# Start-up fill of the query-weight halves moved from Pool to ScalarE, and late context-value products spread through the first two token steps on PE and VectorE

A Trainium2 kernel in raw Bass, reviewed for correctness before it was run.

## The reference

~~~python
import numpy as np
import jax
import jax.numpy as jnp
def _softmax(x, axis=-1):
    return jax.nn.softmax(x, axis=axis)
def _gelu(x):
    return jax.nn.gelu(x, approximate=True)
def _silu(x):
    return jax.nn.silu(x)
def _sigmoid(x):
    return jax.nn.sigmoid(x)
def _layernorm(x, axis=-1, eps=1e-05):
    m = jnp.mean(x, axis=axis, keepdims=True)
    v = jnp.var(x, axis=axis, keepdims=True)
    return (x - m) / jnp.sqrt(v + eps)
def _scatter_add(tgt, idx, src, axis=0):
    return tgt.at[idx].add(src)
def _segment_sum(src, seg, n):
    return jax.ops.segment_sum(src, seg, n)
kernel_name = 'mk_xattn_ffn_d1_seqx_r4_61b588'
def setup_inputs(seed: int=0):
    np.random.seed(seed)
    _w = jnp.asarray
    def _rec_inputs():
        import jax
        import jax.numpy as jnp
        _rk = jax.random.key(seed)
        x = 0.0002279 + 0.9999 * jax.random.normal(jax.random.fold_in(_rk, 1), (4, 1024, 256), jnp.float32)
        _lenS = 1024 - jax.random.randint(jax.random.fold_in(_rk, 7), (4,), 0, max(1, 1024 // 4) + 1, jnp.int32)
        _lenS2 = 77 - jax.random.randint(jax.random.fold_in(_rk, 8), (4,), 0, max(1, 77 // 4) + 1, jnp.int32)
        _ctx_1024P = jax.random.normal(jax.random.fold_in(_rk, 11), (4, 16, 256), jnp.float32)
        _ctx_1024c = jax.random.dirichlet(jax.random.fold_in(_rk, 511), 0.3 * jnp.ones((16,), jnp.float32), (4, 77))
        _ctx_1024t = jnp.einsum('bsk,bkd->bsd', _ctx_1024c, _ctx_1024P)
        _ctx_1024t = _ctx_1024t * jax.lax.rsqrt(jnp.mean(jnp.square(_ctx_1024t)) + 1e-12) * 0.953939
        ctx_1024 = -0.000392918 + 0.999932 * (_ctx_1024t + 0.3 * jax.random.normal(jax.random.fold_in(_rk, 611), (4, 77, 256), jnp.float32))
        fside_Bx16_0 = 0.119436 + 0.907674 * jax.random.normal(jax.random.fold_in(_rk, 12), (4, 16), jnp.float32)
        return (x, ctx_1024, fside_Bx16_0)
    x, ctx_1024, fside_Bx16_0 = _rec_inputs()
    def _L0_xattn_setup():
        import jax, jax.numpy as jnp
        import numpy as np
        DIM = 256
        HEADS = 16
        DIM_HEAD = 64
        INNER = HEADS * DIM_HEAD
        EPS = 1e-05
        def layernorm(x, w, b):
            mu = jnp.mean(x, axis=-1, keepdims=True)
            var = jnp.mean(jnp.square(x - mu), axis=-1, keepdims=True)
            return (x - mu) * jax.lax.rsqrt(var + EPS) * w + b
        key = jax.random.key(seed)
        ks = jax.random.split(key, 9)
        b, n1, n2 = (4, 1024, 64)
        x = jax.random.normal(ks[0], (b, n1, DIM), dtype=jnp.float32)
        latents = jax.random.normal(ks[1], (b, n2, DIM), dtype=jnp.float32)
        shift = jax.random.normal(ks[2], (b, HEADS), dtype=jnp.float32)
        scale = jax.random.normal(ks[3], (b, HEADS), dtype=jnp.float32)
        s = 1.0 / np.sqrt(DIM)
        Wq = jax.random.normal(ks[4], (DIM, INNER), dtype=jnp.float32) * s
        Wkv = jax.random.normal(ks[5], (DIM, 2 * INNER), dtype=jnp.float32) * s
        Wout = jax.random.normal(ks[6], (INNER, DIM), dtype=jnp.float32) * (1.0 / np.sqrt(INNER))
        ln1_w = jnp.ones((DIM,), jnp.float32)
        ln1_b = jnp.zeros((DIM,), jnp.float32)
        ln2_w = jnp.ones((DIM,), jnp.float32)
        ln2_b = jnp.zeros((DIM,), jnp.float32)
        return {'x': x, 'latents': latents, 'shift': shift, 'scale': scale, 'ln1_w': ln1_w, 'ln1_b': ln1_b, 'ln2_w': ln2_w, 'ln2_b': ln2_b, 'Wq': Wq, 'Wkv': Wkv, 'Wout': Wout}
    _L0_xattn_all = _L0_xattn_setup()
    _L0_xattn_in = {k: v for k, v in _L0_xattn_all.items() if k in ('ln1_w', 'ln1_b', 'ln2_w', 'ln2_b', 'Wq', 'Wkv', 'Wout')}
    del _L0_xattn_all
    def _L0_ffn_setup():
        import jax, jax.numpy as jnp
        import numpy as np
        NUM_EXPERTS_TOTAL = 9
        TOP_K = 2
        key = jax.random.key(seed)
        k0, k1, k2, k3, k4 = jax.random.split(key, 5)
        B, S, H, I = (2, 512, 256, 704)
        E = NUM_EXPERTS_TOTAL
        x = jax.random.normal(k0, (B, S, H), dtype=jnp.float32)
        Wr = jax.random.normal(k1, (H, E), dtype=jnp.float32) * 0.02
        Wg = jax.random.normal(k2, (E, H, I), dtype=jnp.float32) * 0.02
        Wu = jax.random.normal(k3, (E, H, I), dtype=jnp.float32) * 0.02
        Wd = jax.random.normal(k4, (E, I, H), dtype=jnp.float32) * 0.02
        return {'x': x, 'Wr': Wr, 'Wg': Wg, 'Wu': Wu, 'Wd': Wd}
    _L0_ffn_all = _L0_ffn_setup()
    _L0_ffn_in = {k: v for k, v in _L0_ffn_all.items() if k in ('Wr', 'Wg', 'Wu', 'Wd')}
    del _L0_ffn_all
    return {'x': x, 'ctx_1024': ctx_1024, 'fside_Bx16_0': fside_Bx16_0, 'L0_xattn_ln1_w': _L0_xattn_in['ln1_w'], 'L0_xattn_ln1_b': _L0_xattn_in['ln1_b'], 'L0_xattn_ln2_w': _L0_xattn_in['ln2_w'], 'L0_xattn_ln2_b': _L0_xattn_in['ln2_b'], 'L0_xattn_Wq': _L0_xattn_in['Wq'], 'L0_xattn_Wkv': _L0_xattn_in['Wkv'], 'L0_xattn_Wout': _L0_xattn_in['Wout'], 'L0_ffn_Wr': _L0_ffn_in['Wr'], 'L0_ffn_Wg': _L0_ffn_in['Wg'], 'L0_ffn_Wu': _L0_ffn_in['Wu'], 'L0_ffn_Wd': _L0_ffn_in['Wd']}
def reference(x, ctx_1024, fside_Bx16_0, L0_xattn_ln1_w, L0_xattn_ln1_b, L0_xattn_ln2_w, L0_xattn_ln2_b, L0_xattn_Wq, L0_xattn_Wkv, L0_xattn_Wout, L0_ffn_Wr, L0_ffn_Wg, L0_ffn_Wu, L0_ffn_Wd):
    import jax
    import jax.numpy as jnp
    def _L0_xattn_ref(x, latents, shift, scale, ln1_w, ln1_b, ln2_w, ln2_b, Wq, Wkv, Wout):
        import jax, jax.numpy as jnp
        import numpy as np
        DIM = 256
        HEADS = 16
        DIM_HEAD = 64
        INNER = HEADS * DIM_HEAD
        EPS = 1e-05
        def layernorm(x, w, b):
            mu = jnp.mean(x, axis=-1, keepdims=True)
            var = jnp.mean(jnp.square(x - mu), axis=-1, keepdims=True)
            return (x - mu) * jax.lax.rsqrt(var + EPS) * w + b
        b = x.shape[0]
        xn = layernorm(x, ln1_w, ln1_b)
        ln = layernorm(latents, ln2_w, ln2_b)
        q = ln @ Wq
        kv = xn @ Wkv
        k, v = jnp.split(kv, 2, axis=-1)
        q = q.reshape(b, -1, HEADS, DIM_HEAD)
        k = k.reshape(b, -1, HEADS, DIM_HEAD)
        v = v.reshape(b, -1, HEADS, DIM_HEAD)
        q = q * (1.0 + scale[:, None, :, None]) + shift[:, None, :, None]
        attn_scale = DIM_HEAD ** (-0.5)
        qk = jnp.einsum('bihd,bjhd->bhij', q.astype(jnp.float32), k.astype(jnp.float32)) * attn_scale
        attn = jax.nn.softmax(qk, axis=-1).astype(v.dtype)
        out = jnp.einsum('bhij,bjhd->bihd', attn, v)
        out = out.reshape(b, -1, INNER)
        return out @ Wout
    def _L0_ffn_ref(x, Wr, Wg, Wu, Wd):
        import jax, jax.numpy as jnp
        import numpy as np
        NUM_EXPERTS_TOTAL = 9
        TOP_K = 2
        B, S, H = x.shape
        E = NUM_EXPERTS_TOTAL
        T = B * S
        logits = jnp.einsum('bsh,he->bse', x, Wr)
        probs = jax.nn.softmax(logits, axis=-1)
        topk_w, topk_idx = jax.lax.top_k(probs, TOP_K)
        topk_w = topk_w / jnp.sum(topk_w, axis=-1, keepdims=True)
        xf = x.reshape(T, H)
        wf = topk_w.reshape(T, TOP_K)
        idxf = topk_idx.reshape(T, TOP_K)
        cw = jnp.zeros((T, E), dtype=x.dtype).at[jnp.arange(T)[:, None], idxf].add(wf)
        gate = jax.nn.silu(jnp.einsum('th,ehi->tei', xf, Wg))
        hidden = gate * jnp.einsum('th,ehi->tei', xf, Wu)
        out = jnp.einsum('tei,eih,te->th', hidden, Wd, cw)
        return out.reshape(B, S, H)
    x = x + _L0_xattn_ref(ctx_1024, _layernorm(x, axis=-1), fside_Bx16_0, fside_Bx16_0, L0_xattn_ln1_w, L0_xattn_ln1_b, L0_xattn_ln2_w, L0_xattn_ln2_b, L0_xattn_Wq, L0_xattn_Wkv, L0_xattn_Wout)
    x = x + _L0_ffn_ref(_layernorm(x, axis=-1), L0_ffn_Wr, L0_ffn_Wg, L0_ffn_Wu, L0_ffn_Wd)
    return x
_drawn_inputs = setup_inputs
def setup_inputs(seed=0):
    import zlib
    import numpy as np
    out = dict(_drawn_inputs(seed))
    spreads = {'L0_xattn_ln1_w': (1.0, 0.2),
     'L0_xattn_ln1_b': (0.0, 0.1),
     'L0_xattn_ln2_w': (1.0, 0.2),
     'L0_xattn_ln2_b': (0.0, 0.282)}
    factors = {'L0_ffn_Wr': 3.867, 'L0_ffn_Wg': 3.44, 'L0_ffn_Wu': 3.399, 'L0_ffn_Wd': 3.408}
    for name, (base, spread) in spreads.items():
        noise = np.random.default_rng([zlib.crc32(name.encode()), seed]).standard_normal(out[name].shape)
        drawn = base * np.exp(spread * noise) if base else spread * noise
        out[name] = jnp.asarray(drawn.astype(out[name].dtype))
    for name, factor in factors.items():
        out[name] = (out[name] * factor).astype(out[name].dtype)
    return out
~~~

## The kernel before

This version passed the check below.

Parts that the change does not touch are left out, as marked.

~~~python
import math
from contextlib import ExitStack
import concourse.bass as bass
from concourse import mybir
F32 = mybir.dt.float32
F32R = mybir.dt.float32r
F16 = mybir.dt.float16
I32 = mybir.dt.int32
U32 = mybir.dt.uint32
ALU = mybir.AluOpType
ACT = mybir.ActivationFunctionType
AX_X = mybir.AxisListType.X
P = 128
B, S, D = 4, 1024, 256
M, H, DH = 77, 16, 64
INNER = H * DH
E, FI = 9, 704
KT = D // P
T = B * S // P
TB = S // P
HK = H * M
EX = E + 1
HKE = HK + EX
DE = D + EX
KC = (HK + P - 1) // P
KLAST = HK - (KC - 1) * P
PAIRS = H // 2
BM = B * M
CR = (BM + P - 1) // P
EPS = 1e-5
QK_SCALE = float(DH) ** -0.5
BATCH_ROWS = [[(max(r * P, b * M) - r * P, min(r * P + P, b * M + M) - r * P, b)
               for b in range(B) if max(r * P, b * M) < min(r * P + P, b * M + M)] for r in range(CR)]
BATCH_PARTS = [[(i0, i1, b) for r0, r1, b in rows for i0, i1 in ((r0, r1 - (r1 - r0) % 16), (r1 - (r1 - r0) % 16, r1)) if i0 < i1]
               for rows in BATCH_ROWS]
KV_PIECES = [slice(n * INNER + i * INNER // 2, n * INNER + (i + 1) * INNER // 2) for i in range(2) for n in range(2)]
X_PARTS = [(0, TB), (TB, TB + 6), (TB + 6, 2 * TB), (2 * TB, 3 * TB), (3 * TB, T)]
STATS_DONE = 4
VALS_FROM = 4
STORE_HEADS = 4
STORE_BUFFERS = 4
MIX_AT = 4
LATE_VALS = 4
IDLE = (18, 12)
POOL_GAPS = 2
HEADS_IN_BANK = 512 // M
SCORE_BANKS = [(h, min(h + HEADS_IN_BANK, H)) for h in range(0, H, HEADS_IN_BANK)]
PT_GROUPS = [(c, min(c + 4, KC)) for c in range(0, KC, 4)]
NG = len(PT_GROUPS)
W = 256
WB = W // P
REGION = B * S + W
MAX_TILES = B * S // W
EARLY = 3
EARLY_ROWS = EARLY * W
EARLY_SEEN = 27
NP = 2 * B * S // W - EARLY
NS = 8
SINGLES_AFTER = (2, 5, 9, 12, 16, 19, 23, 26)
SEGS = 2 * E
assert EARLY_SEEN * 2 * P >= E * EARLY_ROWS
SPARE = 5 * W
ROWS = E * REGION + SPARE
GATE, TOKEN = D, D + 1
ROW = D + 2
FC = (FI + P - 1) // P
FHALF = FI - (FC - 1) * P
FULL = (FC - 1) * P
UNITS = FC // 2
GU = 2 * FI
GUCOLS = KT * GU
WCOLS = GUCOLS + FC * D
PIECES = [(n * FI, (n + 1) * FI) for n in range(2 * KT)] + [(GUCOLS, WCOLS - D), (WCOLS - D, WCOLS)]
assert FHALF * 2 == P and len(PIECES) == 2 * UNITS
UNIT_COLS = [[(2 * u * P, min(2 * u + 2, FC) * P), (FI + FHALF + 2 * u * P, min(FI + FHALF + (2 * u + 2) * P, GU))] for u in range(UNITS)]
WEIGHT_SLOTS = 3
NOTES = 3
TILES = [(WB, n - EARLY) for n in range(EARLY)]
# ... lines 79 to 82 left out
NT = len(TILES)
TILE_UNITS = [UNITS if blocks > 1 else 2 for blocks, _ in TILES]
UNITS_TO = [sum(TILE_UNITS[:t]) for t in range(NT + 1)]
SILUS_TO = [sum(UNITS if blocks > 1 else 1 for blocks, _ in TILES[:t]) for t in range(NT + 1)]
BLOCKS_TO = [sum(blocks for blocks, _ in TILES[:t]) for t in range(NT + 1)]
# ... lines 88 to 95 left out
def program(nc, x, ctx_rows, fside, ln1_w, ln1_b, ln2_w, ln2_b, wq, wkv, wout, wr, wg, wu, wd, wout_turned, out):
    valmat_dram = nc.dram_tensor("valmat_dram", (B, H, M, DE), F32).ap()
    expert_in = nc.dram_tensor("expert_in", (ROWS, ROW), F32).ap()
    with ExitStack() as ctx:
        def sem(name):
            return ctx.enter_context(nc.semaphore(name))
        def sb(name, shape, dt=F32, on=ctx):
            return on.enter_context(nc.sbuf_tensor(name, shape, dt))
        banks = ctx.enter_context(nc.psum_tensor("banks", [P, 8, 512], F32))
# ... lines 105 to 399 left out
        PREP_V = 0
        PREP_WQ = PREP_V + PAIRS
        PREP = PREP_WQ + PAIRS
        STORE_PAIRS = STORE_HEADS // 2
        STORES = H // STORE_HEADS * CR
        VALS = STORES * STORE_PAIRS
        SOON_STORES = STORES // CR * (CR - 1)
        SOON_VALS = SOON_STORES * STORE_PAIRS
        MATS = H * KT
        STATS_AT = 2 * TB
        X_OFF_AT = STATS_AT + 4
        LAST_BANKS = (3, 6, 7)
        TURN_AT = MATS - len(LAST_BANKS)
        VAL_LOAD = 2 * 16
        WEIGHT_LOADS = 3 * 16
# ... lines 415 to 443 left out
        VAL_CHUNKS = [(0, 3), (3, 6), (6, KC - 1), (KC - 1, KC)]
# ... lines 445 to 453 left out
        def val_banks(m):
            first = 2 * (m % 2) if m < SOON_VALS else 3 + 3 * (m % 2)
            return banks[:, first:first + 2, 0:DE]
        def late_vals(s):
            return range(SOON_VALS + s * LATE_VALS, min(SOON_VALS + (s + 1) * LATE_VALS, VALS))
        def result_bank(t, a):
# ... lines 460 to 464 left out
        def _(sp):
# ... lines 466 to 469 left out
            for i, v in enumerate((ln1_w, ln1_b, ln2_w, ln2_b)):
                sp.dma_start(ln_rows[i * KT:(i + 1) * KT, :], v.rearrange("(k p) -> k p", p=P)).then_inc(small_loaded, 16)
            sp.dma_start(side_row[:], fside.rearrange("b h -> (b h)").unsqueeze(0)).then_inc(small_loaded, 16)
            for i, cols in enumerate(KV_PIECES):
                sp.dma_start(wkv_sb[:, :, cols], wkv.rearrange("(k p) n -> p k n", p=P)[:, :, cols]
# ... lines 475 to 573 left out
            load_gate_up(most_expert, spare_wgt[:], early_gu_loaded)
            sp.wait_ge(scores_done, T * len(SCORE_BANKS))
            for i in range(4):
                sp.wait_ge(scattered[i], 32 * len(range(i, EARLY_SEEN, 4)))
            for t in range(2):
                load_tokens(t)
# ... lines 580 to 642 left out
        def _(pool):
            nc.gpsimd.memset(ident[:], 0.0).then_inc(consts_zero, 1)
            nc.gpsimd.memset(ones[:], 1.0).then_inc(consts_zero, 1)
            nc.gpsimd.memset(minus_half[:], -0.5).then_inc(consts_zero, 1)
            nc.gpsimd.memset(eps[:], EPS).then_inc(consts_zero, 1)
            nc.gpsimd.memset(blank[:], 0.0).then_inc(consts_zero, 1)
            nc.gpsimd.memset(wr_sb[:, :, E:], 0.0).then_inc(consts_zero, 1)
            nc.gpsimd.memset(euler[:], math.e).then_inc(consts_zero, 1)
            pool.wait_ge(consts_zero, 7)
            nc.gpsimd.affine_select(out=ident[:], in_=ident[:], compare_op=ALU.not_equal, fill=1.0, base=0,
                                    pattern=[[-1, P]], channel_multiplier=1).then_inc(consts_made, 1)
            nc.gpsimd.affine_select(out=before_f[:], in_=ones[:], compare_op=ALU.is_gt, fill=0.0, base=0,
                                    pattern=[[1, P]], channel_multiplier=-1).then_inc(consts_made, 1)
            for to, step, n in ((expert_ids, 1, E), (region_start, REGION, E), (picks_sum, REGION // P, E), (tile_ids, 1, NP)):
                nc.gpsimd.iota(to[:], pattern=[[step, n]], base=0, channel_multiplier=0,
                               allow_small_or_imprecise_dtypes=True).then_inc(consts_made, 1)
            nc.gpsimd.iota(pair_start[:, 0:E - 1], pattern=[[REGION, E - 1]], base=0, channel_multiplier=0,
                           allow_small_or_imprecise_dtypes=True)
            nc.gpsimd.iota(pair_start[:, E - 1:E], pattern=[[REGION, 1]], base=(E - 1) * REGION - P, channel_multiplier=0,
                           allow_small_or_imprecise_dtypes=True)
            for to, first in ((tile_steps, 0), (half_steps, P)):
                nc.gpsimd.iota(to[:], pattern=[[W, MAX_TILES]], base=first, channel_multiplier=0,
                               allow_small_or_imprecise_dtypes=True).then_inc(consts_made, 1)
            for to, first, n in ((token_ids[:], 0, T), (blank[:, :, TOKEN], B * S, WB)):
                nc.gpsimd.iota(to, pattern=[[P, n]], base=first, channel_multiplier=1,
                               allow_small_or_imprecise_dtypes=True).then_inc(blank_made, 1)
            pool.wait_ge(consts_made, 2)
            nc.gpsimd.tensor_copy(before[:], before_f[:]).then_inc(consts_made, 1)
            nc.gpsimd.tensor_copy(ones_h[:], ones[:]).then_inc(consts_made, 1)
            pool.wait_ge(ctx_stats, 1)
            nc.gpsimd.tensor_tensor(c_rstd[:], c_rstd[:], minus_half[:, 0:CR], ALU.pow).then_inc(ctx_rstd, 1)
            pool.wait_ge(wkv_split, len(KV_PIECES))
            nc.gpsimd.memset(wq_head[:], 1.0 / D).then_inc(halves_filled, 1)
            pool.wait_ge(consts_made, 10)
            X_CHAIN = 13
            def x_variance(b):
                own = slice(b * TB, (b + 1) * TB)
                done = b * X_CHAIN
                mean, odd, var = (z[:, own] for z in (x_mean, x_odd, x_var))
                pool.wait_ge(x_counted, b + 1)
                nc.gpsimd.tensor_tensor(odd, x_stats[:, own, 4], x_stats[:, own, 1], ALU.subtract).then_inc(x_chain, 1)
                nc.gpsimd.tensor_tensor(var, x_stats[:, own, 2], x_stats[:, own, 5], ALU.add).then_inc(x_chain, 1)
                nc.gpsimd.tensor_tensor(mean, x_stats[:, own, 1], x_stats[:, own, 4], ALU.add).then_inc(x_chain, 1)
                pool.wait_ge(x_chain, done + 2)
                nc.gpsimd.tensor_tensor(odd, odd, odd, ALU.mult).then_inc(x_chain, 1)
                nc.gpsimd.tensor_scalar(var, var, 4.0 / D, None, ALU.mult).then_inc(x_chain, 1)
                pool.wait_ge(x_chain, done + 5)
                nc.gpsimd.tensor_tensor(var, var, odd, ALU.add).then_inc(x_chain, 1)
            def x_root(b, part):
                cols = slice(b * TB + part * TB // 2, b * TB + (part + 1) * TB // 2)
                done = b * X_CHAIN + 6 + 2 * part
                pool.wait_ge(x_chain, done)
                nc.gpsimd.tensor_scalar(x_var[:, cols], x_var[:, cols], (1.0 + EPS) / 4, EPS * EPS, ALU.mult, ALU.add).then_inc(x_chain, 1)
                pool.wait_ge(x_chain, done + 1)
                nc.gpsimd.tensor_tensor(x_rstd[:, cols], x_var[:, cols], minus_half[:, 0:TB // 2], ALU.pow).then_inc(x_chain, 1)
            def x_offset(b):
                own = slice(b * TB, (b + 1) * TB)
# ... lines 700 to 707 left out
            def x_lacks(b):
                own = slice(b * TB, (b + 1) * TB)
                pool.wait_ge(x_chain, b * X_CHAIN + X_CHAIN)
                nc.gpsimd.tensor_tensor(x_mean[:, own], x_dev[:, own], x_mean[:, own], ALU.subtract).then_inc(x_lack_begun, 1)
                if not b:
                    pool.wait_ge(prep_moved, PREP)
                pool.wait_ge(x_lack_begun, b + 1)
                nc.gpsimd.tensor_tensor(x_lack[:, own, :], x_mean[:, own].unsqueeze(2).to_broadcast([P, TB, E]),
                                        wr_sum[:, 0:E].unsqueeze(1).to_broadcast([P, TB, E]), ALU.mult).then_inc(x_lack_made, 1)
            x_variance(0)
            x_root(0, 0)
# ... lines 719 to 726 left out
            def second_row(t, c):
                row = xn[c % 4]
                nc.gpsimd.tensor_copy(row[:, 1, 0:D], row[:, 0, 0:D]).then_inc(rows_made, 1)
                nc.gpsimd.tensor_copy(row[:, :, TOKEN], token_ids[:, bass.ds(t, 1)].to_broadcast([P, 2])).then_inc(rows_made, 1)
            def make_rows(t, c):
                second_gate(t, c)
# ... lines 733 to 742 left out
            def gate_sum(t, c):
                pool.wait_ge(gap_exp_done, t + 1)
                nc.gpsimd.tensor_tensor(gate_den[c % 2][:], gap_exp[c % 2][:], ones[:, 0:1], ALU.add).then_inc(gate_den_made, 1)
            def gap_power(t, c):
                scaled, power = gap[c % 2], gap_exp[c % 2]
# ... lines 748 to 806 left out
            second_row(T - 1, T - 1)
            scatter(T - 2, T - 2)
            second_gate(T - 1, T - 1)
            scatter(T - 1, T - 1)
            def add_results(t):
                i = t % 2
                for a in range(TILES[t][0]):
                    pool.wait_ge(res_ready, BLOCKS_TO[t] + a + 1)
                    nc.gpsimd.indirect_dma_start(out, bass.IndirectOffsetOnAxis(ap=tok_id[:, t % NOTES, a:a + 1], axis=0),
                                                 res[i][:, a, :], None, compute_op=ALU.add).then_inc(added, 16)
                pool.wait_ge(added, BLOCKS_TO[t + 1] * 16)
            pool.wait_ge(sums_stored, 16 * (B + 1))
            pool.wait_ge(last_stored, 16)
            for t in range(NT):
                if t + 2 < NT:
                    note(t + 2)
                pool.wait_ge(tok_noted, t + 1)
                add_results(t)
        @block.scalar
        def _(act):
            def round_kv(pieces):
                for i in pieces:
                    act.wait_ge(wkv_loaded[i], 16)
                    nc.scalar.activation(wkv_hi[:, :, KV_PIECES[i]], wkv_sb[:, :, KV_PIECES[i]], ACT.Copy).then_inc(wkv_hi_made, 1)
            round_kv(range(1))
            act.wait_ge(small_made, 1)
            act.wait_ge(ctx_made, 1)
            nc.scalar.activation(c_t[:, 0, :], prep_bank(0)[:, 0:BM], ACT.Identity,
                                 bias=ln_cols[:, 1, 0:1], scale=ln_cols[:, 0, 0:1]).then_inc(act_turned, 1)
            act.wait_ge(act_turned, 1)
            nc.scalar.activation(c_parts[0][:, 0, :], c_t[:, 0, :], ACT.Copy).then_inc(ctx_hi, 1)
            act.wait_ge(dve_turned, 1)
            nc.scalar.activation(c_parts[0][:, 1, :], c_t[:, 1, :], ACT.Copy).then_inc(ctx_hi, 1)
            round_kv(range(1, len(KV_PIECES)))
            for c in range(PAIRS):
                act.wait_ge(prep_made, PREP_V + c + 1)
                src = prep_bank(PREP_V + c)
                nc.scalar.activation(v_whole[:, :, c, :], src[:, 0:(CR - 1) * P].rearrange("p (r n) -> p r n", n=P), ACT.Copy)
                nc.scalar.activation(v_last[:, c, :], src[:, (CR - 1) * P:BM], ACT.Copy).then_inc(prep_moved, 1)
            act.wait_ge(halves_filled, 1)
            for c in range(PAIRS):
                act.wait_ge(prep_made, PREP_WQ + c + 1)
                for i in range(2):
                    rows = slice(i * DH, (i + 1) * DH)
                    nc.scalar.activation(wq_head[rows, c, i, :], prep_bank(PREP_WQ + c)[rows, 0:D], ACT.Copy)
                if not c:
                    nc.scalar.activation(wr_sum[:], prep_bank(PREP_WQ)[:, DE:DE + EX], ACT.Copy)
                nc.scalar.activation(wout_sb[:, c, D:], prep_bank(PREP_WQ + c)[:, D:DE], ACT.Copy).then_inc(prep_moved, 1)
            def round_router():
                for k in range(KT):
                    ins = nc.scalar.activation(keymat[0][:, :, k * HKE + HK:(k + 1) * HKE],
                                               wr_sb[:, k, :].unsqueeze(1).to_broadcast([P, B, EX]), ACT.Copy)
                ins.then_inc(wr_cols_hi, 1)
            def val_move(m):
                n, c = val_place(m)
                rows = context_rows(store_place(n)[1])
                act.wait_ge(val_made, m + 1)
                if n >= STORE_BUFFERS:
                    act.wait_ge(val_stored[n % STORE_BUFFERS], stored_before(n))
                nc.scalar.activation(staging(n)[0:rows, 2 * c:2 * c + 2, :], val_banks(m)[0:rows], ACT.Copy).then_inc(val_moved[m % 2], 1)
            def normed_plus_one(t, i):
                act.wait_ge(x_off_made, t // TB + 1)
                nc.scalar.activation(zn[i][:], xs[:, t * D:(t + 1) * D], ACT.Identity,
                                     bias=x_off[:, t:t + 1], scale=x_rstd[:, t:t + 1]).then_inc(zn_ready, 1)
            def turn_move(s, c):
                act.wait_ge(turn_done, s + 2)
                nc.scalar.activation(zn_t[(c + 1) % 2][0][:], bank[5][:, 0:KT * P].rearrange("p (k n) -> p k n", n=P),
                                     ACT.Copy).then_inc(turn_moved, 1)
            for m in range(MATS):
                h, k = key_place(m)
# ... lines 877 to 880 left out
                nc.scalar.activation(keymat[0][:, :, at:at + M], mat_bank(m)[:, 0:BM].rearrange("p (b k) -> p b k", b=B),
                                     ACT.Copy).then_inc(mat_hi, 1)
                if m % 2 and m < SOON_VALS:
                    val_move(m - 1)
# ... lines 885 to 890 left out
            def softmax_exp(t, c, i):
                act.wait_ge(row_min_made, t * len(SCORE_BANKS) + i + 1)
                h0, h1 = SCORE_BANKS[i]
                for h in range(h0, h1):
# ... lines 895 to 898 left out
            def val_round(b, g):
                act.wait_ge(valmat_loaded, (b + 1) * VAL_LOAD)
                nc.scalar.activation(val_chunk(valmat_hi, b, g), val_chunk(valmat_f, b, g), ACT.Copy).then_inc(valmat_hi_made, 1)
            def prob_round(t, c, g):
                act.wait_ge(prob_turned, t * NG + (g + 1))
# ... lines 904 to 908 left out
            def step(s, c):
# ... lines 910 to 933 left out
                if has(s, 3) and s - 3 < T - POOL_GAPS:
                    act.wait_ge(gap_ready, s - 2)
                    act.wait_ge(y_rstd_made, s - 2)
                    nc.scalar.activation(gap_exp[(c - 3) % 2][:], gap[(c - 3) % 2][:], ACT.Exp, scale=y_rstd[:]).then_inc(gap_exp_done, 1)
                if s == 1:
                    for g in range(len(VAL_CHUNKS)):
# ... lines 940 to 943 left out
            def tok_move(t):
                act.wait_ge(tok_turned, t + 1)
                nc.scalar.activation(tokens_t(t, 0), turned_tokens(t), ACT.Copy).then_inc(tok_moved, 1)
            def weights_of(t):
                if not is_pair(t):
# ... lines 949 to 951 left out
            def round_pieces(t, u, src):
                act.wait_ge(*weights_loaded(t, True))
                for p0, p1 in PIECES[2 * u:2 * u + 2]:
                    nc.scalar.activation(wgt_hi[half_of(t)][:, p0:p1], src[:, p0:p1], ACT.Copy).then_inc(weights_hi, 1)
            def round_down(t, src):
                act.wait_ge(*weights_loaded(t, False))
                if t > EARLY:
                    act.wait_ge(down_done, t - 1)
                for p0, p1 in PIECES[2 * KT:]:
                    nc.scalar.activation(wgt_hi[half_of(t)][:, p0:p1], src[:, p0:p1], ACT.Copy).then_inc(down_hi, 1)
            def early_round(u):
                if not u:
# ... lines 964 to 968 left out
            def early_down_round():
                act.wait_ge(early_d_loaded, WEIGHT_LOADS)
                for p0, p1 in PIECES[2 * KT:]:
                    nc.scalar.activation(wgt_hi[0][:, p0:p1], spare_wgt[:, p0:p1], ACT.Copy).then_inc(early_hi, 1)
            def silu(t, u):
                q = (UNITS_TO[t] + u) % 2
# ... lines 975 to 983 left out
            def hid_round(t, u):
                q, i = (UNITS_TO[t] + u) % 2, t % 2
                act.wait_ge(hid_made, UNITS_TO[t] + u + 1)
                if u < UNITS - 1:
                    nc.scalar.activation(hid[i][0][:, 2 * u:2 * u + 2, :], hid_f[q][:], ACT.Copy).then_inc(hid_hi, 1)
                else:
                    nc.scalar.activation(hid[i][0][:, FC - 2, :], hid_f[q][:, 0, :], ACT.Copy)
                    nc.scalar.activation(hid[i][0][0:FHALF, FC - 1, :], hid_f[q][0:FHALF, 1, :], ACT.Copy).then_inc(hid_hi, 1)
            def single_hid_round(t):
                i, singles = t % 2, TILES[t][1]
                whole, fifth, half = turned_hid(t)
                act.wait_ge(hid_turned, singles * 2 + 1)
                nc.scalar.activation(hid[i][0][:, 0:FC - 2, 0:P], whole, ACT.Copy).then_inc(hid_hi, 1)
                act.wait_ge(hid_turned, singles * 2 + 2)
                nc.scalar.activation(hid[i][0][:, FC - 2, 0:P], fifth, ACT.Copy)
                nc.scalar.activation(hid[i][0][0:FHALF, FC - 1, 0:P], half, ACT.Copy).then_inc(hid_hi, 1)
            def res_move(t):
                i = t % 2
# ... lines 1002 to 1068 left out
        def _(pe):
# ... lines 1070 to 1078 left out
            nc.tensor.transpose(bank[2][:, 0:4 * KT], ln_rows[:], ident[0:4 * KT, 0:4 * KT])
            nc.tensor.matmul(bank[2][:, P:P + B * H], ones[0:1, :], side_row[:], start=True, stop=True).then_inc(small_turned, 1)
            idle(IDLE[0])
            pe.wait_ge(ctx_normed, 1)
# ... lines 1083 to 1095 left out
            for c in range(PAIRS):
                pe.wait_ge(wkv_split, 1 if c < PAIRS // 2 else 3)
                if c >= 4:
                    pe.wait_ge(keys_moved, c - 3)
                turned_kv(bank[4 + c % 4], c).then_inc(keys_made, 1)
                pe.wait_ge(wkv_split, 2 if c < PAIRS // 2 else 4)
                turned_kv(fill(PREP_V + c), PAIRS + c).then_inc(prep_made, 1)
            pe.wait_ge(mix_made, 1)
# ... lines 1104 to 1119 left out
            pe.wait_ge(wout_loaded, 16)
            def val(m):
                n, c = val_place(m)
                group, r = store_place(n)
# ... lines 1124 to 1185 left out
            def unit_free(t, u):
                n = UNITS_TO[t] + u
                if n < 2:
                    pe.wait_ge(exp_done, T * len(SCORE_BANKS) - 1 + n)
                else:
                    pe.wait_ge(hid_made, n - 1)
                if u == 1 and t and not is_pair(t - 1):
                    pe.wait_ge(hid_ready, n - 2)
            def gate_up(t, u, between=None):
# ... lines 1195 to 1199 left out
                for f in range(2 * u, 2 * u + 2):
                    if between is not None and f % 2:
                        between()
                    starts = [(0, f * P), (W, FI + FHALF + f * P)] if f < FC - 1 else [(0, FULL)]
# ... lines 1204 to 1223 left out
                mm.then_inc(ranks_done, 1)
            def step(s, c):
                if s == 2:
                    for moved in val_moved:
                        pe.wait_ge(moved, VALS // 2)
                if has(s, 2):
                    pe.wait_ge(prob_ready, s - 1)
                    for g in range(NG - 1):
                        turn_probs(s - 2, c - 2, g)
                if s == T + 1:
                    gate_up(0, 0)
                    ranks(T - 3)
                if has(s, 0):
                    pe.wait_ge(zn_split, s + 1)
                    for i in range(len(SCORE_BANKS)):
                        if i == len(SCORE_BANKS) - 1 and has(s, 2):
                            turn_probs(s - 2, c - 2, NG - 1)
                        if not s:
                            pe.wait_ge(mat_lo, keys_for(i))
                            if i == len(SCORE_BANKS) - 1:
                                pe.wait_ge(wr_cols_split, 1)
                        else:
                            pe.wait_ge(exp_done, (s - 1) * len(SCORE_BANKS) + i + 1)
                        scores(s, c, i).then_inc(scores_done, 1)
                elif has(s, 2):
                    turn_probs(s - 2, c - 2, NG - 1)
                if s == T:
                    tok_turn(0)
                if has(s, -1):
                    turn(s, c)
                if has(s, 2):
                    if c > 2:
                        pe.wait_ge(att_added, s - 2)
                    for g in range(NG):
                        if (s - 2) % TB == 0:
                            pe.wait_ge(valmat_split, (s - 2) // TB * len(VAL_CHUNKS) + 2 + g)
                        mm = attend(s - 2, c - 2, g)
                    mm.then_inc(att_done, 1)
                for m in late_vals(s):
                    val(m)
                if has(s, 3) and s != T and s < T + 2:
                    ranks(s - 3)
            for s in range(T + 2):
                step(s, s)
            gate_up(0, 1)
            tok_turn(1)
            gate_up(0, 2, between=lambda: ranks(T - 1))
            def single_gate_up(t):
                i = t % 2
                pe.wait_ge(*gate_up_split(t, 0))
                pe.wait_ge(tok_split, t + 1)
                w = [gate_up_of(x) for x in (wgt_hi[i], wgt_lo[i])]
                for n in range(3):
                    if n != 1:
                        unit_free(t, n // 2)
                    cols = slice(n * 512, min(n * 512 + 512, GU))
                    to = unit_banks(t, n // 2)[:, n % 2, 0:cols.stop - cols.start]
                    for k in range(KT):
                        mm = product(to, [tokens_t(t, part)[:, k, :] for part in range(2)], [x[:, k, cols] for x in w], k == 0, k == KT - 1)
                    if n:
                        mm.then_inc(gu_done, 1)
            def hid_turn(t):
                whole, fifth, half = turned_hid(t)
# ... lines 1287 to 1351 left out
        def _(dve):
# ... lines 1353 to 1374 left out
            def rest_kv(pieces):
                for i in pieces:
                    cols = KV_PIECES[i]
                    dve.wait_ge(wkv_hi_made, i + 1)
                    nc.vector.tensor_tensor(wkv_lo[:, :, cols], wkv_sb[:, :, cols], wkv_hi[:, :, cols].bitcast(F32),
                                            ALU.subtract).then_inc(wkv_split, 1)
            rest_kv(range(1))
            dve.wait_ge(ctx_made, 2)
# ... lines 1383 to 1388 left out
            rest_kv(range(1, len(KV_PIECES)))
            dve.wait_ge(consts_zero, 6)
            dve.wait_ge(consts_made, 1)
            nc.vector.tensor_tensor(q_mix[:], ln_cols[:, 3, :], ln_cols[:, 2, :], ALU.subtract)
# ... lines 1393 to 1424 left out
            def token_stats(t0, t1):
# ... lines 1426 to 1428 left out
                if t1 % TB == 0:
                    ins.then_inc(x_counted, 1)
            def val_move(m):
                n, c = val_place(m)
                rows = context_rows(store_place(n)[1])
# ... lines 1434 to 1463 left out
            def val_rest(b, g):
                dve.wait_ge(valmat_hi_made, b * len(VAL_CHUNKS) + g + 1)
                nc.vector.tensor_tensor(val_chunk(valmat_lo, b, g), val_chunk(valmat_f, b, g), val_chunk(valmat_hi, b, g).bitcast(F32),
                                        ALU.subtract).then_inc(valmat_split, 1)
# ... lines 1468 to 1488 left out
            def softmax_min(t, c, i):
                h0, h1 = SCORE_BANKS[i]
                dve.wait_ge(scores_done, t * len(SCORE_BANKS) + (i + 1))
                nc.vector.tensor_reduce(row_min[c % 2][:, h0:h1], bank[i][:, 0:(h1 - h0) * M].rearrange("p (h k) -> p h k", k=M),
                                        AX_X, ALU.min).then_inc(row_min_made, 1)
            def own_logits(t, c):
                h0, h1 = SCORE_BANKS[-1]
                at = (h1 - h0) * M
                dve.wait_ge(scores_done, (t + 1) * len(SCORE_BANKS))
                dve.wait_ge(x_lack_made, t // TB + 1)
                nc.vector.scalar_tensor_tensor(out=x_logits[c % 4][:], in0=bank[len(SCORE_BANKS) - 1][:, at:at + E],
                                               scalar=x_dev[:, t:t + 1], in1=x_lack[:, t, :], op0=ALU.mult, op1=ALU.subtract)
            def softmax_inv(t, c):
                dve.wait_ge(exp_done, (t + 1) * len(SCORE_BANKS))
                nc.vector.reciprocal(row_inv[c % 2][:], row_sum[c % 2][:]).then_inc(inv_done, 1)
            def all_logits(t, c):
# ... lines 1505 to 1515 left out
            def route():
                settle()
                nc.vector.tensor_tensor(pick[:], expert_ids[:].unsqueeze(1).to_broadcast([P, 2, E]),
                                        top8_id[:, 0:2].unsqueeze(2).to_broadcast([P, 2, E]), ALU.is_equal)
                settle()
                nc.vector.tensor_tensor(picks[:], pick[:, 0, :], pick[:, 1, :], ALU.add).then_inc(picks_ready, 1)
            def find_most():
# ... lines 1523 to 1527 left out
                nc.vector.max_index(most_id[0:1, :], top_seen[0:1, :], seen[0:1, :]).then_inc(most_found, 1)
                settle()
                nc.vector.tensor_tensor(most[0:1, :], expert_ids[0:1, :], most_id[0:1, 0:1].to_broadcast([1, E]), ALU.is_equal)
            def allot(t, c):
                dve.wait_ge(ranks_done, t + 1)
                nc.vector.tensor_tensor(picked[:], pick[:], bank[7][:, 16:16 + E].unsqueeze(1).to_broadcast([P, 2, E]), ALU.mult)
                nc.vector.tensor_tensor(picks_sum[:], picks_sum[:], picks[:], ALU.add)
                settle()
                nc.vector.tensor_reduce(slot_f[:], picked[:], AX_X, ALU.add)
                settle()
                nc.vector.tensor_copy(top_slot[c % 4][:], slot_f[:]).then_inc(slot_ready, 1)
            def first_gate(t, c):
                dve.wait_ge(gate_den_made, t + 1)
                nc.vector.reciprocal(xn[c % 4][:, 0, GATE:GATE + 1], gate_den[c % 2][:]).then_inc(gate_made, 1)
            def step(s, c):
                if has(s, 3):
                    add_attention(s - 3)
                if s == EARLY_SEEN + 4:
                    find_most()
                if has(s, 2):
                    for g in range(NG - 1):
                        prob_rest(s - 2, c - 2, g)
                if has(s, 0):
                    softmax_min(s, c, 0)
                if s == 2:
                    for g in range(2, len(VAL_CHUNKS)):
                        val_rest(0, g)
                if has(s, 3):
                    all_logits(s - 3, c - 3)
                if has(s, 4):
                    first_gate(s - 4, c - 4)
                    allot(s - 4, c - 4)
                if has(s, 1) and s > 1:
                    softmax_inv(s - 1, c - 1)
                if has(s, 0):
                    softmax_min(s, c, 1)
                    own_logits(s, c)
                    softmax_min(s, c, 2)
                if has(s, 3):
                    top_two(c - 3)
                if has(s, 2):
                    prob_rest(s - 2, c - 2, NG - 1)
                if s == T:
                    tok_rest(0)
                    early_rest(0)
                if has(s, -1):
                    zn_rest(s, c)
                for m in late_vals(s):
                    val_move(m)
                if s == 1:
                    for g in range(2):
                        val_rest(0, g)
                if has(s, 3):
                    normalise(s - 3, c - 3)
                    route()
                if not s:
                    softmax_inv(s, c)
                ahead = s // TB + 1
                if ahead < B:
                    t = ahead * TB + 2 * (s % TB)
                    if s % TB < STATS_DONE and t >= X_PARTS[1][1]:
                        token_stats(t, t + 2)
                    if s % TB >= VALS_FROM:
                        val_rest(ahead, s % TB - VALS_FROM)
            def table_ends():
                nc.vector.tensor_copy(next_row[:], bank[7][:, 32:32 + E])
                settle()
                nc.vector.tensor_copy(tail_row[:], next_row[:]).then_inc(tail_row_made, 1)
            def table_counts():
                nc.vector.scalar_tensor_tensor(out=rows_end[:], in0=most[:], scalar=-float(EARLY_ROWS), in1=next_row[:],
                                               op0=ALU.mult, op1=ALU.add)
                settle()
# ... lines 1600 to 1602 left out
            def tiles_over(rows, steps, to):
                nc.vector.tensor_tensor(tile_used[:], rows[:].unsqueeze(2).to_broadcast([P, E, MAX_TILES]),
                                        steps[:].unsqueeze(1).to_broadcast([P, E, MAX_TILES]), ALU.is_gt)
                settle()
                nc.vector.tensor_reduce(to[:], tile_used[:], AX_X, ALU.add)
                settle()
            def table_tiles():
                tiles_over(pair_rows, half_steps, tiles_of)
                nc.vector.tensor_tensor_scan(tiles_upto[:], ones[:, 0:E], tiles_of[:], 0.0, ALU.mult, ALU.add)
                nc.vector.tensor_scalar(jump[:], tiles_of[:], -float(W), float(REGION), ALU.mult, ALU.add)
                settle()
            def table_experts():
                nc.vector.tensor_tensor(past[:], tile_ids[:].unsqueeze(2).to_broadcast([P, NP, E]),
                                        tiles_upto[:].unsqueeze(1).to_broadcast([P, NP, E]), ALU.is_ge)
                settle()
                nc.vector.tensor_reduce(table_f[:, 0, :], past[:], AX_X, ALU.add)
                settle()
                nc.vector.tensor_tensor(past[:], past[:], jump[:].unsqueeze(1).to_broadcast([P, NP, E]), ALU.mult)
                nc.vector.tensor_scalar(expert_f[:], table_f[:, 0, :], float(E - 1), None, ALU.min)
                nc.vector.tensor_tensor(shifted[0:1, :], table_f[0:1, 0, :], most_id[0:1, 0:1].to_broadcast([1, NP]), ALU.is_equal)
# ... lines 1623 to 1848 left out
_INS = ["x", "ctx_1024", "fside_Bx16_0", "L0_xattn_ln1_w", "L0_xattn_ln1_b", "L0_xattn_ln2_w", "L0_xattn_ln2_b",
        "L0_xattn_Wq", "L0_xattn_Wkv", "L0_xattn_Wout", "L0_ffn_Wr", "L0_ffn_Wg", "L0_ffn_Wu", "L0_ffn_Wd"]
def kernel(**inputs):
# ... lines 1852 to 1856 left out
    for name in _INS:
        a = np.ascontiguousarray(inputs[name])
        arrays[f"in_{name}"] = a
        args.append(nc.dram_tensor(f"in_{name}", a.shape, mybir.dt.from_np(a.dtype), kind="ExternalInput").ap())
    a = np.ascontiguousarray(inputs["L0_xattn_Wout"].T)
    arrays["in_wout_turned"] = a
    args.append(nc.dram_tensor("in_wout_turned", a.shape, mybir.dt.from_np(a.dtype), kind="ExternalInput").ap())
    args.append(nc.dram_tensor("result", (B * S + W, D), F32, kind="ExternalOutput").ap())
# ... lines 1865 to 1868 left out
~~~

## The change

The change takes the 1/D fill of `wq_head` off Pool, where it waited for the key/value weight split. ScalarE now does it at the start, as a scaled copy of a broadcast one, before the first weight piece has to be rounded. The eight late value products of steps 0 and 1 are split in two halves per step. The first half runs on PE right after the first score bank, and VectorE moves those results between the softmax minima, so neither engine meets all four products at the end of the step.

~~~diff
--- before.py
+++ after.py
@@ -670,10 +670,8 @@
             nc.gpsimd.tensor_copy(before[:], before_f[:]).then_inc(consts_made, 1)
             nc.gpsimd.tensor_copy(ones_h[:], ones[:]).then_inc(consts_made, 1)
             pool.wait_ge(ctx_stats, 1)
             nc.gpsimd.tensor_tensor(c_rstd[:], c_rstd[:], minus_half[:, 0:CR], ALU.pow).then_inc(ctx_rstd, 1)
-            pool.wait_ge(wkv_split, len(KV_PIECES))
-            nc.gpsimd.memset(wq_head[:], 1.0 / D).then_inc(halves_filled, 1)
             pool.wait_ge(consts_made, 10)
             X_CHAIN = 13
             def x_variance(b):
                 own = slice(b * TB, (b + 1) * TB)
@@ -827,8 +825,11 @@
             def round_kv(pieces):
                 for i in pieces:
                     act.wait_ge(wkv_loaded[i], 16)
                     nc.scalar.activation(wkv_hi[:, :, KV_PIECES[i]], wkv_sb[:, :, KV_PIECES[i]], ACT.Copy).then_inc(wkv_hi_made, 1)
+            act.wait_ge(consts_zero, 7)
+            nc.scalar.activation(wq_head[:].rearrange("p c i n -> p (c i) n"),
+                                 ones[:, 0:1].unsqueeze(1).to_broadcast([P, H, D]), ACT.Copy, scale=1.0 / D).then_inc(halves_filled, 1)
             round_kv(range(1))
             act.wait_ge(small_made, 1)
             act.wait_ge(ctx_made, 1)
             nc.scalar.activation(c_t[:, 0, :], prep_bank(0)[:, 0:BM], ACT.Identity,
@@ -1244,8 +1245,11 @@
                                 pe.wait_ge(wr_cols_split, 1)
                         else:
                             pe.wait_ge(exp_done, (s - 1) * len(SCORE_BANKS) + i + 1)
                         scores(s, c, i).then_inc(scores_done, 1)
+                        if not i:
+                            for m in late_vals(s)[:LATE_VALS // 2]:
+                                val(m)
                 elif has(s, 2):
                     turn_probs(s - 2, c - 2, NG - 1)
                 if s == T:
                     tok_turn(0)
@@ -1258,9 +1262,9 @@
                         if (s - 2) % TB == 0:
                             pe.wait_ge(valmat_split, (s - 2) // TB * len(VAL_CHUNKS) + 2 + g)
                         mm = attend(s - 2, c - 2, g)
                     mm.then_inc(att_done, 1)
-                for m in late_vals(s):
+                for m in late_vals(s)[LATE_VALS // 2:]:
                     val(m)
                 if has(s, 3) and s != T and s < T + 2:
                     ranks(s - 3)
             for s in range(T + 2):
@@ -1548,8 +1552,10 @@
                     for g in range(NG - 1):
                         prob_rest(s - 2, c - 2, g)
                 if has(s, 0):
                     softmax_min(s, c, 0)
+                for m in late_vals(s)[:1]:
+                    val_move(m)
                 if s == 2:
                     for g in range(2, len(VAL_CHUNKS)):
                         val_rest(0, g)
                 if has(s, 3):
@@ -1560,8 +1566,10 @@
                 if has(s, 1) and s > 1:
                     softmax_inv(s - 1, c - 1)
                 if has(s, 0):
                     softmax_min(s, c, 1)
+                    for m in late_vals(s)[1:LATE_VALS // 2]:
+                        val_move(m)
                     own_logits(s, c)
                     softmax_min(s, c, 2)
                 if has(s, 3):
                     top_two(c - 3)
@@ -1571,9 +1579,9 @@
                     tok_rest(0)
                     early_rest(0)
                 if has(s, -1):
                     zn_rest(s, c)
-                for m in late_vals(s):
+                for m in late_vals(s)[LATE_VALS // 2:]:
                     val_move(m)
                 if s == 1:
                     for g in range(2):
                         val_rest(0, g)
~~~

## The check

The check is the build for the chip, then a run in the instruction-level simulator with its race detector on. The run must end, and the outputs must be finite and agree with the reference within bounds. The ways it can end:

A. it passes
B. a data race: two accesses to the same memory (SBUF, PSUM or DRAM) that nothing orders, a PSUM bank conflict among them
C. a semaphore race: a wait that different increments can meet, or an increment or clear that is not ordered with a wait and can change what the wait sees
D. deadlock or hang: instructions wait on each other for ever, whether the build finds the cycle, the simulator stops, or the run times out
E. NaN or inf turns up in an output or on the way
F. wrong values: finite, but they differ from the reference by more than the check allows
G. a read of memory that was never written or still holds another tile's data, or an access out of bounds
H. the build refuses the kernel: no space, an operand or instruction that the hardware rules do not allow, or a check of the builder such as low-precision accumulation
I. the chip stops the program with an error

## The review, before the run

**Counts.** `CR` is 3, so `STORES` is 12, `VALS` 24 and `SOON_VALS` 16. `late_vals(0)` is 16..19, `late_vals(1)` is 20..23, and every later range is empty, so its slices are empty too. PE emits 16, 17 after score bank 0 and 18, 19 at the step's end; step 1 does the same with 20..23. VectorE moves 16, 17, 18, 19 in that order. Both engines keep ascending m, so `val_made` and `val_moved` keep their meaning. Each `val_moved` semaphore still reaches 12 for `pe.wait_ge(moved, VALS // 2)` at s == 2.

The new PE block sits under `has(s, 0)`, as does VectorE's `[1:LATE_VALS // 2]`. Both hold at s = 0 and 1, so no product is dropped or made twice.

**Deadlock.**
- VectorE at step 0 waits for score bank 0, then val 16. PE issues both before score bank 1.
- `softmax_min(s, c, 1)` needs score bank 1, which PE issues after val 17 without needing that move.
- Vals 18 and 19 reuse the banks of 16 and 17, whose moves come before `zn_rest` on VectorE.
- Vals 20 and 21 need moves 18 and 19, which end step 0.
- Staging for stores 8..11 needs soon stores 4..7, which need only moves made before the steps. No cycle appears.

**Mixed increments on `val_moved[0]`.** ScalarE makes the first eight and VectorE the rest. VectorE's move 16 needs val 16, which should follow the eighth ScalarE move through `val`'s bank-reuse wait. That order is unchanged.

**PSUM banks: the place of least trust.** Late vals use `3 + 3 * (m % 2)`: banks 3–4 for even m, 6–7 for odd. Scores use banks 0–2 and the turn uses bank 5, so those are disjoint. The last three key matrices use `LAST_BANKS = (3, 6, 7)`, and bank 4 probably holds matrix 28.

Before the change, val 16 followed all three `pe.wait_ge(mat_lo, keys_for(i))`, the last presumably covering all 32 matrices. Now only `keys_for(0)` has been waited for, perhaps 12. Safety needs a wait inside `val`, or `zn_split` raised by VectorE after its last matrix remainder. Both bodies are left out. Without either, PE would overwrite a bank that ScalarE or VectorE still drains. The Trainium skill's "PSUM — Partial Sum Buffer" says such same-bank access is not arbitrated. The explicit handoff wait at s == 2 suggests that bank changes are guarded, but no shown line closes this.

**`wq_head` fill.** The removed `pool.wait_ge(wkv_split, len(KV_PIECES))` could have protected shared storage: `wkv_sb` and an F32 `wq_head` are both 4096 words per partition. It could equally have kept a Pool write off the port shared with VectorE. The Trainium skill's "SBUF — State Buffer" gives ScalarE its own ports, so moving the fill there, rather than only dropping the wait, fits the second reading. The allocation is not shown.

`ones` is ready: `act.wait_ge(consts_zero, 7)` covers all seven Pool memsets. `halves_filled` still reaches 1, and ScalarE waits for it before overwriting halves. PE's later reads follow `prep_moved`.

**Pool's lost wait.** `x_variance(0)` waits for `x_counted`, raised by VectorE after its splits. `x_lacks(0)` waits for `prep_moved`. The order it gave survives transitively.

**Shapes and numerics.** `p c i n -> p (c i) n` gives [128, 16, 256], matching the broadcast [P, H, D]. The scale 1/256 is exact, so the stored value equals the old memset. Copy with an immediate scale is an ordinary activation. The moved products use the same operands, so values do not change.

Chances: A 0.59, B 0.29, C 0.01, D 0.03, E 0.01, F 0.03, G 0.01, H 0.02, I 0.01.

Forecast: A

## The result

The version failed with a data race.

~~~text
PsumBankConflict: PSUM bank conflict (core 0): PE WRITE(banks) and the earlier Activation READ(banks) both use PSUM bank 3, partitions 0-31, and nothing orders them: the earlier instruction is Activation instruction #95 and engine PE is only synchronized with Activation instructions through #94. Two engines may not access one 2048-byte PSUM bank within the same 32-partition quadrant at the same time, reads included and whether or not their bytes overlap (here partitions 0-127 on Activation and 0-51 on PE): the bank is one single-ported RAM per partition and the hardware does not arbitrate. On trn2 the NEFF runs to completion and NRT reports TRAINIUM_NC_ERROR_TYPE_PSUM_COLLISION (NRT_EXEC_COMPLETED_WITH_ERR, code 1004), a colliding read can return corrupted data and a colliding Activation or DVE write is mostly dropped; measured for every pairing of a PE write, an Activation read or write and a DVE read or write in one block, clean across quadrants and across banks. Order the two with a semaphore wait, or put them on different banks. (neuron-cc's scheduler fences such pairs, in a pass concourse does not run; Tile serializes the accesses to each PSUM bank.)
Prior Instruction I-6882 : ACT Activation wait:S[mat_made]>=30 out=[dt.float32r@keymat_hi_set+2320:[[9936, 128], [2484, 4], [1, 77]]] in=[dt.float32@banks_set+1536:[[4096, 128], [1, 308]], 0, 1, 0] func=ActivationFunctionType.Copy  update:S[mat_hi]++1
Current Instruction I-11027 :  PE Matmult wait:S[val_moved0]>=8 out=[dt.float32@banks_set+1536:[[4096, 52], [1, 266]]] in=[dt.float32@xs_set+6064:[[8192, 64], [1, 266]], dt.float32@xs_set+5648:[[8192, 64], [1, 52]]] start_tensor_calc=True stop_tensor_calc=True tile_size=(64, 64) tile_position=(0, 0) 
~~~

## The repair

A later version passed the same check. Against the failing version:

~~~diff
--- before.py
+++ after.py
@@ -1241,18 +1241,20 @@
                             turn_probs(s - 2, c - 2, NG - 1)
                         if not s:
                             pe.wait_ge(mat_lo, keys_for(i))
                             if i == len(SCORE_BANKS) - 1:
                                 pe.wait_ge(wr_cols_split, 1)
                         else:
                             pe.wait_ge(exp_done, (s - 1) * len(SCORE_BANKS) + i + 1)
                         scores(s, c, i).then_inc(scores_done, 1)
                         if not i:
+                            if not s:
+                                pe.wait_ge(mat_lo, MATS)
                             for m in late_vals(s)[:LATE_VALS // 2]:
                                 val(m)
                 elif has(s, 2):
                     turn_probs(s - 2, c - 2, NG - 1)
                 if s == T:
                     tok_turn(0)
                 if has(s, -1):
                     turn(s, c)
                 if has(s, 2):
~~~

## Why

**The two accesses.** The tool names both sides of the conflict.

- The earlier one is an Activation that waits `S[mat_made]>=30` and reads `banks_set+1536`, 308 columns wide. 1536 is 3 × 512, so this is bank 3. `MATS` is 16 × 2 = 32 and `LAST_BANKS = (3, 6, 7)` holds the last three matrices, which puts matrix 29 in bank 3. That agrees with the wait for 30. The output offset agrees too: 2320 − 1242 = 1078 = 14 × 77, which is head 14 of the second key half.
- The later one is a PE matmul into the same bank, `[[4096, 52], [1, 266]]`. 52 is 308 − 256, the last context row group, and 266 is `DE`. Late value products use `3 + 3 * (m % 2)`, so an even product starts at bank 3. The wait `val_moved0>=8` fits product 16, the first late one, which follows eight even moves.

**Why nothing orders them.** ScalarE makes the eighth even move, of product 14, in the trip m = 15 of its matrix loop (`if m % 2 and m < SOON_VALS: val_move(m - 1)`). That is fourteen trips before it reads matrix 29. So `val_moved0>=8` says nothing about bank 3's last matrix.

Before the change, product 16 came at the end of step 0, after all three waits `pe.wait_ge(mat_lo, keys_for(i))`. The last of these must let scores use every key, so it evidently reaches 32. Those waits were written for the scores, but they also handed the banks from the matrices to the late products.

The change puts `for m in late_vals(s)[:LATE_VALS // 2]:` directly after score bank 0. Of these waits, only the one for `keys_for(0)` has been passed there. With six heads in the bank it is probably 12, though its definition is left out; the message shows that it does not cover matrix 29. `zn_split` does not cover it either, since PE is "only synchronized with Activation instructions through #94" and the read is #95.

Product 17 has the same gap: it uses banks 6 and 7, where matrices 30 and 31 lie. The message names one pair only, so this one follows from the code and was not seen in the run.

**The repair.** `if not s:` with `pe.wait_ge(mat_lo, MATS)` makes PE wait for all 32 remainders before product 16. By its name and by the split into high and low parts, `mat_lo` counts VectorE's remainder, which needs ScalarE's rounded copy first. The wait therefore covers both readers of banks 3, 6 and 7. Step 0 alone needs it, because PE waits are in program order and no key matrix is made after that.

This is a cure, not a silenced check: the write cannot start until the reads have finished, and the later version passed. The price is that score bank 1 of step 0 now also waits for the last matrix, so some of the early overlap is lost at that step. No timing is shown.

**Unrelated lines.** The `wq_head` fill on ScalarE, the removed Pool wait and the split of VectorE's moves all stay in the passing version. They have no part in the failure.

**Not settled.** The bodies of `val`, `keys_for` and the `mat_lo` increments are left out. What instruction #94 is remains open. `TURN_AT = MATS - len(LAST_BANKS)` suggests that the first token's turn is placed just before matrix 29, which would explain a sync that ends there, but this is an inference.

## On a chip

Yes, if the two overlap in time: the Trainium skill's "PSUM — Partial Sum Buffer" reports that a TensorE write against a ScalarE read of one bank and quadrant raises `PSUM_COLLISION`, ends with status 1004 and can give the reader wrong data. By the code, columns 0 to 265 are also shared, so a write that lands before the read would replace key-matrix values even without a collision. How often PE would actually get there first is not shown.

## The review in hindsight

The review named the cause and chose another letter. It pointed at `LAST_BANKS = (3, 6, 7)`, at product 16 in banks 3–4, and at the loss of the later `keys_for` waits, and called this the place of least trust; then it forecast a pass with B at 0.29.

The step that went wrong is "The explicit handoff wait at s == 2 suggests that bank changes are guarded". That wait is on `val_moved` and guards a different handover, from the late products to what follows. It shows that handovers are guarded by hand at fixed points in program order, which is a reason to ask what guarded this one. The one wait in view that evidently covered every matrix was the last `mat_lo` wait, which the change moved past.

One of the two escapes could be weakened from printed lines. The review itself spoke of "`val`'s bank-reuse wait"; for product 16 that is a wait for product 14's move, which ScalarE makes at m = 15, long before matrix 29. The other escape, `zn_split`, had a printed hint against it in `TURN_AT`, which is 29, the index of the first matrix in `LAST_BANKS`. The bodies that would have settled it were left out, so some doubt was fair.

## What to carry to other kernels

When work is moved earlier in one engine's program, list every wait it used to follow and ask what else each wait was ordering. A wait written for one consumer's data may also be the only handover of a PSUM bank between two phases. For each bank that changes use, find the wait that covers the last access by each other engine, and check that count with numbers; a semaphore that counts the new user's own earlier trips need not cover the old user. A guard seen at another handover is no evidence for this one.
